# A change to a kernel

A Trainium2 kernel in raw Bass. Each change is traced through the code before it is run; then its result is given, and at the end why.

## The inputs

From the reference program:

~~~python
kernel_name = 'mk_seq_postln_d1_jaxref_r4_1a34f2'
~~~

The reference program's inputs, by name, type and shape:

~~~text
L0_attn_x: float32 [4, 1024, 256]
L0_attn_Wq: float32 [256, 256]
L0_attn_Wk: float32 [256, 256]
L0_attn_Wv: float32 [256, 256]
L0_attn_Wo: float32 [256, 256]
L0_ffn_ln_w: float32 [256]
L0_ffn_ln_b: float32 [256]
L0_ffn_router_w: float32 [256, 8]
L0_ffn_gate_w: float32 [8, 256, 512]
L0_ffn_up_w: float32 [8, 256, 512]
L0_ffn_down_w: float32 [8, 512, 256]
L0_ffn_sh_gate: float32 [256, 512]
L0_ffn_sh_up: float32 [256, 512]
L0_ffn_sh_down: float32 [512, 256]
~~~

## The kernel

This version passes the check below. Parts that the changes do not touch are left out, as marked.

~~~python
from contextlib import ExitStack
import itertools
import concourse.bass as bass
from concourse import mybir
import numpy as np
F32 = mybir.dt.float32
BF16 = mybir.dt.bfloat16
I32 = mybir.dt.int32
ALU = mybir.AluOpType
ACT = mybir.ActivationFunctionType
X = mybir.AxisListType.X
P = 128
BATCH, SEQ, D = 4, 1024, 256
# ... lines 14 to 16 left out
DC = D // P
BLOCK = 512
BT = BLOCK // P
# ... lines 20 to 34 left out
EXPERTS = 8
# ... lines 36 to 48 left out
    def sb(self, name, shape, dtype=F32):
        return self.ctx.enter_context(self.nc.sbuf_tensor(name, shape, dtype))
# ... lines 51 to 105 left out
    last, previous = {}, {}
    for user in users:
        previous[user] = last.get(bank[user])
        last[bank[user]] = user
# ... lines 110 to 257 left out
def project(nc, io, keep, scratch):
# ... lines 259 to 267 left out
    with ExitStack() as ctx:
        b = Bufs(nc, ctx)
        w_qk = b.sb("w_qk", [P, 2, DC, D])
        w_v = b.sb("w_v", [P, DC, D])
        tables = b.sb("tables", [P, 2, 4, BLOCK])
        x_t = b.sb("x_t", [P, BLOCKS, DC, BLOCK])
# ... lines 274 to 290 left out
        x_cols = io["x_cols"].rearrange("(c p) t -> p c t", p=P)
        block = ctx.enter_context(nc.Block())
        @block.sync
        def _(sp):
# ... lines 295 to 305 left out
            sp.dma_start(w_qk[:, 0], io["Wq"].rearrange("(c p) o -> p c o", p=P)).then_inc(wq_in, 16)
            sp.dma_start(tables[:, 0], io["tables"][:, 0]).then_inc(tables_in[0], 16)
            sp.dma_start(w_v[:], io["Wv"].rearrange("(c p) o -> p c o", p=P)).then_inc(wv_in, 16)
            sp.dma_start(w_qk[:, 1], io["Wk"].rearrange("(c p) o -> p c o", p=P)).then_inc(wk_in, 16)
            load_x(1)
            sp.dma_start(tables[:, 1], io["tables"][:, 1]).then_inc(tables_in[1], 16)
            sp.dma_start(keep["wo_t"][:], io["Wo"].rearrange("(c p) o -> p c o", p=P)).then_inc(wo_in, 16)
# ... lines 313 to 326 left out
        def _(pe):
            def pair(k):
                i, which = k // 2, k % 2
                wait(pe, qk_read, k - 1)
                for e in range(2):
                    for c in range(DC):
                        last = nc.tensor.matmul(qk_ps[:, k % 2, e], w_qk[:, which, c, e * P:(e + 1) * P],
                                                x_t[:, i, c], start=(c == 0), stop=(c == DC - 1))
                last.then_inc(qk_done, 1)
            def values(k):
                i, half = k // 2, k % 2
                wait(pe, v_kept, k - 1)
                for t in range(2):
                    for c in range(DC):
                        at = (2 * half + t) * P
                        last = nc.tensor.matmul(v_ps[:, k % 2, t], x_t[:, i, c, at:at + P], w_v[:, c],
                                                start=(c == 0), stop=(c == DC - 1))
# ... lines 344 to 380 left out
                i, half = k // 2, k % 2
                batch, odd = i // 2, i % 2
                act.wait_ge(v_done, k + 1)
                dst = v_all[:, batch * GROUPS:(batch + 1) * GROUPS, odd * BT + 2 * half:odd * BT + 2 * half + 2]
                nc.scalar.copy(dst.rearrange("p g t e -> p t g e"),
                               v_ps[:, k % 2].rearrange("p t (g e) -> p t g e", g=GROUPS)).then_inc(v_kept, 1)
            for k in range(PAIRS):
                high(k)
                late = k == PAIRS - 1
                for n in values_after[k][:2] if late else values_after[k]:
                    keep_v(n)
                mid(k)
            for n in values_after[PAIRS - 1][2:]:
                keep_v(n)
            m.negate(act, first)
        @block.vector
        def _(dve):
            def turn(k):
                i, which = k // 2, k % 2
                dve.wait_ge(qk_done, k + 1)
                wide = [P, 2, BLOCK]
                cos = tables[:, i % 2, 2 * which].unsqueeze(1).to_broadcast(wide)
                sin = tables[:, i % 2, 2 * which + 1].unsqueeze(1).to_broadcast(wide)
                nc.vector.tensor_tensor(cosed[:, k % 2], qk_ps[:, k % 2], cos, ALU.mult)
                wait(dve, rot_ready, k)
                nc.vector.tensor_tensor(sined_ps[:], qk_ps[:, k % 2], sin, ALU.mult).then_inc(qk_read, 1)
            def add(k):
                dve.wait_ge(qk_read, k + 1)
                wait(dve, rest_ready, k - 1)
                wait(dve, high_ready, k - 1)
                nc.vector.tensor_tensor(rot[:, k % 2, 0], cosed[:, k % 2, 0], sined_ps[:, 1], ALU.subtract)
                nc.vector.tensor_tensor(rot[:, k % 2, 1], cosed[:, k % 2, 1], sined_ps[:, 0],
                                        ALU.add).then_inc(rot_ready, 1)
            for k in range(PAIRS):
                if k == 0:
                    dve.wait_ge(tables_in[0], 16)
                if k == 2:
                    dve.wait_ge(tables_in[1], 16)
                turn(k)
                add(k)
            dve.wait_ge(m.wide_made, 1)
            m.reduce(dve, first, range(m.PIECES))
            m.combine(dve, first)
            m.reduce(dve, second, range(m.EARLY))
        @block.gpsimd
        def _(pool):
            nc.gpsimd.memset(keep["ident"][:], 0.0).then_inc(ident_half, 1)
            pool.wait_ge(ident_half, 1)
            nc.gpsimd.affine_select(out=keep["ident"][:], in_=keep["ident"][:], compare_op=ALU.not_equal, fill=1.0,
                                    base=0, pattern=[[-1, P]], channel_multiplier=1).then_inc(ident_made, 1)
            pool.wait_ge(ident_made, 1)
            m.make_masks(pool)
            def subtract_high(k):
                pool.wait_ge(high_ready, k + 1)
                wait(pool, low_ready, k - 1)
                nc.gpsimd.tensor_tensor(rest[:, k % 2], rot[:, k % 2], parts[:, k % RING, 0],
                                        ALU.subtract).then_inc(rest_ready, 1)
            def subtract_mid(k):
                pool.wait_ge(mid_ready, k + 1)
                nc.gpsimd.tensor_tensor(parts[:, k % RING, 2], rest[:, k % 2], parts[:, k % RING, 1],
                                        ALU.subtract).then_inc(low_ready, 1)
            pool.wait_ge(m.k_ones, 1)
            for k in range(PAIRS):
                subtract_high(k)
                if k:
                    subtract_mid(k - 1)
            subtract_mid(PAIRS - 1)
            pool.wait_ge(low_ready, PAIRS)
            m.split_neg(pool, first)
def rope_tables():
    dim = np.arange(0, DK, 2, dtype=np.float32)
    inv_freq = (np.float32(1.0) / np.power(np.float32(THETA), dim / np.float32(DK))).astype(np.float32)
    angle = np.arange(SEQ, dtype=np.float32)[None, :] * inv_freq[:, None]
    pair = np.arange(P) // GROUP % (DK // 2)
    cos, sin = np.cos(angle)[pair], np.sin(angle)[pair]
    scale = np.float32(DK ** -0.5)
    both = np.stack([cos * scale, sin * scale, cos, sin], axis=1).astype(np.float32)
    return np.ascontiguousarray(both.reshape(P, 4, 2, BLOCK).transpose(0, 2, 1, 3))
def rope_order():
    return [(g * GROUP + h) * DK + 2 * j + e
# ... lines 461 to 475 stand in the diff
        self.heads = b.sb("heads_in", [P, 2, BT, GROUPS, GD])
        self.heads_t = b.sb("heads_t", [P, DC, BLOCK])
        self.x1 = b.sb("x1", [P, 2, BT, D])
        self.xf = b.sb("xf", [P, BT, D])
        self.xf_t = b.sb("xf_t", [P, 2, DC, BLOCK])
        self.row = b.sb("row", [P, 2, BT, RECORD])
        self.stats = b.sb("stats", [P, BT, 6])
        self.moments = b.sb("moments", [P, BT, 2])
        self.var_eps = b.sb("var_eps", [P, BT])
        self.rstd = b.sb("rstd", [P, BT])
        self.minus_half = b.sb("minus_half", [P, BT])
        self.top = b.sb("top", [P, BT])
        self.score = b.sb("score", [P, 2, BT])
        self.is_top = b.sb("is_top", [P, BT, EXPERTS])
        self.candidate = b.sb("candidate", [P, BT, EXPERTS])
        self.number = b.sb("number", [P, BT, EXPERTS])
        self.number_i = b.sb("number_i", [P, BT, EXPERTS], I32)
        self.first = b.sb("first", [P, BT])
        self.chosen = b.sb("chosen", [P, BT, EXPERTS])
        self.chosen_bf = b.sb("chosen_bf", [P, BT + 1, EXPERTS], BF16)
        self.rank = b.sb("rank", [P, BT, EXPERTS])
        self.place = b.sb("place", [P, BT])
        self.place_i = b.sb("place_i", [P, 2, BT], I32)
        self.rank_now = b.sb("rank_now", [P, BT])
        self.counts = b.sb("counts", [P, EXPERTS])
        self.before = b.sb("before", [P, P], BF16)
        self.ones = b.sb("ones", [P, P], BF16)
        self.token_i = b.sb("token_i", [P, BT], I32)
        self.token = b.sb("token", [P, 2, BT])
        self.tail_row = b.sb("tail_row", [P, RECORD])
        self.tail_token_i = b.sb("tail_token_i", [P, 1], I32)
        self.lane_i = b.sb("lane_i", [P, EXPERTS], I32)
        self.slot_i = b.sb("slot_i", [P, SLOTS], I32)
        self.ones_e = b.sb("ones_e", [P, EXPERTS])
        self.ffn_in, self.small_in = b.sem("ffn_in"), b.sem("small_in")
        self.res_in = [b.sem("res_in0"), b.sem("res_in1")]
        self.heads_in = [b.sem("heads_in0"), b.sem("heads_in1")]
        self.const_step, self.vec_const = b.sem("const_step"), b.sem("vec_const")
        self.heads_turned, self.heads_t_kept = b.sem("heads_turned"), b.sem("heads_t_kept")
        self.wo_done, self.x1_made, self.xf_made = b.sem("wo_done"), b.sem("x1_made"), b.sem("xf_made")
        self.xf_turned, self.xf_t_kept = b.sem("xf_turned"), b.sem("xf_t_kept")
        self.routed, self.chosen_made, self.ranked, self.placed = (
            b.sem("routed"), b.sem("chosen_made"), b.sem("ranked"), b.sem("placed"))
        self.moments_made, self.rstd_made = b.sem("moments_made"), b.sem("rstd_made")
        self.pool_step = b.sem("pool_step")
        self.top_made, self.tanh_made, self.score_made, self.row_made, self.token_made = (
            b.sem("top_made"), b.sem("tanh_made"), b.sem("score_made"), b.sem("row_made"), b.sem("token_made"))
        self.rows_scattered = [b.sem("rows_scattered0"), b.sem("rows_scattered1")]
        self.sums_scattered = [b.sem("sums_scattered0"), b.sem("sums_scattered1")]
        self.front_step, self.up_done, self.added = b.sem("front_step"), b.sem("up_done"), b.sem("added")
        self.dve_stood, self.pool_stood = b.sem("dve_stood"), b.sem("pool_stood")
        self.front_ps = self.route_ps = None
    def load(self, sp, i, batch, odd):
        wait(sp, self.xf_made, i - 1)
        wait(sp, self.heads_turned, i - 1)
        sp.dma_start(self.res[:, odd], self.x_blocks[i]).then_inc(self.res_in[odd], 16)
        for g in range(GROUPS):
            sp.dma_start(self.heads[:, odd, :, g], self.scratch["heads"][batch * GROUPS + g, odd].rearrange(
                "p (t e) -> p t e", t=BT)).then_inc(self.heads_in[odd], 16)
    def turn_heads(self, pe, i, batch, odd):
        nc = self.nc
        pe.wait_ge(self.heads_in[odd], 16 * GROUPS * (batch + 1))
        wait(pe, self.xf_t_kept, i)
        for c in range(DC):
            for t in range(BT):
                last = nc.tensor.transpose(
                    self.front_ps[:, c, t * P:(t + 1) * P],
                    self.heads[:, odd, t, 2 * c:2 * c + 2].rearrange("p g e -> p (g e)"), self.ident[:])
        last.then_inc(self.heads_turned, 1)
    def times_wo(self, pe, i, batch, odd, tiles=range(BT)):
        nc = self.nc
        pe.wait_ge(self.heads_t_kept, i + 1)
        for t in tiles:
            for c in range(DC):
                last = nc.tensor.matmul(self.front_ps[:, t // 2, t % 2 * D:(t % 2 + 1) * D],
                                        self.heads_t[:, c, t * P:(t + 1) * P], self.wo_t[:, c],
                                        start=(c == 0), stop=(c == DC - 1))
        if t == BT - 1:
            last.then_inc(self.wo_done, 1)
    def turn_xf(self, pe, i, batch, odd):
        nc = self.nc
        pe.wait_ge(self.xf_made, i + 1)
        for c in range(DC):
            for t in range(BT):
                last = nc.tensor.transpose(self.front_ps[:, c, t * P:(t + 1) * P],
                                           self.xf[:, t, c * P:(c + 1) * P], self.ident[:])
        last.then_inc(self.xf_turned, 1)
    def route(self, pe, i, batch, odd):
# ... lines 564 to 573 stand in the diff
        nc = self.nc
        pe.wait_ge(self.chosen_made, i + 1)
        out = self.route_ps[:, self.RANKS:self.RANKS + (BT + 1) * EXPERTS].rearrange("p (t e) -> p t e", e=EXPERTS)
        nc.tensor.matmul(out, self.before[:], self.chosen_bf[:], start=True, stop=False)
        for t in range(BT):
            last = nc.tensor.matmul(out[:, t + 1:], self.ones[:], self.chosen_bf[:, t].unsqueeze(1).to_broadcast(
                [P, BT - t, EXPERTS]), start=False, stop=(t == BT - 1))
        last.then_inc(self.ranked, 1)
    def keep_heads(self, act, copy, i, batch, odd):
        act.wait_ge(self.heads_turned, i + 1)
        wait(act, self.wo_done, i)
        copy(self.heads_t[:], self.front_ps[:]).then_inc(self.heads_t_kept, 1)
    def keep_xf(self, act, copy, i, batch, odd):
        act.wait_ge(self.xf_turned, i + 1)
        wait(act, self.up_done, BT * (i - 1))
        copy(self.xf_t[:, odd], self.front_ps[:]).then_inc(self.xf_t_kept, 1)
    def make_tanh(self, act, i, batch, odd):
        nc = self.nc
        act.wait_ge(self.top_made, i + 1)
        nc.scalar.activation(self.score[:, 0], self.top[:], ACT.Tanh, scale=0.5).then_inc(self.tanh_made, 1)
    def scale_rows(self, act, i, batch, odd):
        nc = self.nc
        act.wait_ge(self.score_made, i + 1)
        wait(act, self.rows_scattered[odd], 16 * BT * batch)
        for t in range(BT):
            last = nc.scalar.activation(self.row[:, odd, t, :D], self.xf[:, t], ACT.Copy, scale=self.score[:, 1, t:t + 1])
        last.then_inc(self.row_made, 1)
    def link(self, dve, i, instruction):
        self.n += 1
        instruction.then_inc(self.front_step, 1)
        dve.wait_ge(self.front_step, self.VEC_STEPS * i + self.n)
    def take_moments(self, dve, i, source):
        nc = self.nc
        for t in range(BT):
            last = nc.vector.bn_stats(self.stats[:, t], source[:, t])
        self.link(dve, i, last)
        stand(dve, self.dve_stood)
        for t in range(BT):
            last = nc.vector.bn_aggr(self.moments[:, t], self.stats[:, t])
        last.then_inc(self.moments_made, 1)
    def add_heads(self, dve, i, batch, odd):
        nc = self.nc
        self.n = 0
        dve.wait_ge(self.wo_done, i + 1)
        dve.wait_ge(self.res_in[odd], 16 * (batch + 1))
        self.link(dve, i, nc.vector.tensor_tensor(
            self.res[:, odd].rearrange("p t d -> p (t d)"), self.front_ps[:].rearrange("p c n -> p (c n)"),
            self.res[:, odd].rearrange("p t d -> p (t d)"), ALU.add))
        wait(dve, self.rstd_made, 2 * i)
        self.take_moments(dve, i, self.res[:, odd])
    def norm_first(self, dve, i, batch, odd):
        nc = self.nc
        dve.wait_ge(self.rstd_made, 2 * i + 1)
        wait(dve, self.added, BT * (i - 1))
        for t in range(BT):
            last = nc.vector.tensor_scalar(self.x1[:, odd, t], self.res[:, odd, t], self.moments[:, t, 0:1],
                                           self.rstd[:, t:t + 1], ALU.subtract, ALU.mult)
        self.link(dve, i, last)
        self.take_moments(dve, i, self.x1[:, odd])
    def scale_second(self, dve, i, batch, odd):
        nc = self.nc
        dve.wait_ge(self.rstd_made, 2 * i + 2)
        wait(dve, self.row_made, i)
        for t in range(BT):
            last = nc.vector.scalar_tensor_tensor(self.xf[:, t], self.x1[:, odd, t], self.moments[:, t, 0:1], self.ln_w[:],
                                                  ALU.subtract, ALU.mult)
        self.link(dve, i, last)
    def shift_second(self, dve, i, batch, odd):
        nc = self.nc
        for t in range(BT):
            last = nc.vector.scalar_tensor_tensor(self.xf[:, t], self.xf[:, t], self.rstd[:, t:t + 1], self.ln_b[:],
                                                  ALU.mult, ALU.add)
        last.then_inc(self.xf_made, 1)
    def choose(self, dve, i, batch, odd):
# ... lines 648 to 654 stand in the diff
        self.link(dve, i, nc.vector.tensor_tensor(self.is_top[:], logits, self.top[:].unsqueeze(2).to_broadcast(wide), ALU.is_ge))
        self.link(dve, i, nc.vector.scalar_tensor_tensor(self.candidate[:], self.is_top[:], -float(EXPERTS), self.number[:],
                                               ALU.mult, ALU.add))
        self.link(dve, i, nc.vector.tensor_reduce(self.first[:], self.candidate[:], X, ALU.min))
        self.link(dve, i, nc.vector.tensor_scalar(self.first[:], self.first[:], float(EXPERTS), None, ALU.add))
        self.link(dve, i, nc.vector.tensor_tensor(self.chosen[:], self.number[:], self.first[:].unsqueeze(2).to_broadcast(wide),
                                        ALU.is_equal))
        wait(dve, self.ranked, i)
        nc.vector.tensor_copy(self.chosen_bf[:, :BT], self.chosen[:]).then_inc(self.chosen_made, 1)
        wait(dve, self.rows_scattered[odd], 16 * BT * batch)
        nc.vector.tensor_copy(self.row[:, odd, :, D], self.token[:, odd]).then_inc(self.token_made, 1)
    def make_score(self, dve, i, batch, odd):
        nc = self.nc
        dve.wait_ge(self.tanh_made, i + 1)
        wait(dve, self.row_made, i)
        nc.vector.tensor_scalar(self.score[:, 1], self.score[:, 0], 0.5, 0.5, ALU.mult, ALU.add).then_inc(self.score_made, 1)
    def find_place(self, dve, i, batch, odd):
        nc = self.nc
        dve.wait_ge(self.ranked, i + 1)
        wide = [P, BT, EXPERTS]
        ranks = self.route_ps[:, self.RANKS:self.RANKS + (BT + 1) * EXPERTS].rearrange("p (t e) -> p t e", e=EXPERTS)
        self.link(dve, i, nc.vector.tensor_tensor(self.rank[:], ranks[:, :BT],
                                        self.counts[:].unsqueeze(1).to_broadcast(wide), ALU.add))
        self.link(dve, i, nc.vector.tensor_tensor(self.counts[:], self.counts[:], ranks[:, BT], ALU.add))
        self.link(dve, i, nc.vector.tensor_tensor(self.rank[:], self.rank[:], self.chosen[:], ALU.mult))
        self.link(dve, i, nc.vector.tensor_reduce(self.rank_now[:], self.rank[:], X, ALU.add))
        self.link(dve, i, nc.vector.scalar_tensor_tensor(self.place[:], self.first[:], float(REGION), self.rank_now[:],
                                               ALU.mult, ALU.add))
        wait(dve, self.rows_scattered[odd], 16 * BT * batch)
        wait(dve, self.sums_scattered[odd], 16 * BT * batch)
        nc.vector.tensor_copy(self.place_i[:, odd], self.place[:]).then_inc(self.placed, 1)
        dve.wait_ge(self.token_made, i + 1)
        self.link(dve, i, nc.vector.tensor_scalar(self.token[:, odd], self.token[:, odd], float(2 * BLOCK), None, ALU.add))
        while self.n < self.VEC_STEPS:
            self.link(dve, i, nc.vector.tensor_copy(self.place[:, :1], self.place[:, 1:2]))
    def make_rstd(self, pool, i, which):
        nc = self.nc
        k = 2 * i + which
        pool.wait_ge(self.moments_made, k + 1)
        stand(pool, self.pool_stood)
        nc.gpsimd.tensor_scalar(self.var_eps[:], self.moments[:, :, 1], EPS, None, ALU.add).then_inc(self.pool_step, 1)
        pool.wait_ge(self.pool_step, k + 1)
        nc.gpsimd.tensor_tensor(self.rstd[:], self.var_eps[:], self.minus_half[:], ALU.pow).then_inc(self.rstd_made, 1)
    def make_consts(self, pool):
        nc = self.nc
        nc.gpsimd.memset(self.minus_half[:], -0.5).then_inc(self.const_step, 1)
        nc.gpsimd.memset(self.ones[:], 1.0).then_inc(self.const_step, 1)
        nc.gpsimd.memset(self.before[:], 1.0).then_inc(self.const_step, 1)
        nc.gpsimd.iota(self.number_i[:], pattern=[[0, BT], [1, EXPERTS]], base=0,
                       channel_multiplier=0).then_inc(self.const_step, 1)
        nc.gpsimd.iota(self.token_i[:], pattern=[[P, BT]], base=0, channel_multiplier=1).then_inc(self.const_step, 1)
        nc.gpsimd.iota(self.tail_token_i[:], pattern=[[0, 1]], base=TOKENS, channel_multiplier=1).then_inc(self.const_step, 1)
        nc.gpsimd.iota(self.lane_i[:], pattern=[[REGION, EXPERTS]], base=0, channel_multiplier=1).then_inc(self.const_step, 1)
        nc.gpsimd.iota(self.slot_i[:], pattern=[[1, SLOTS]], base=0, channel_multiplier=0).then_inc(self.const_step, 1)
# ... lines 709 to 715 stand in the diff
                                pattern=[[1, P]], channel_multiplier=-1).then_inc(self.const_step, 1)
        pool.wait_ge(self.const_step, self.CONSTS)
    def start_vector(self, dve):
        nc = self.nc
        nc.vector.memset(self.counts[:], 0.0).then_inc(self.vec_const, 1)
        nc.vector.memset(self.chosen_bf[:], 0.0).then_inc(self.vec_const, 1)
        dve.wait_ge(self.vec_const, 2)
        dve.wait_ge(self.const_step, self.CONSTS)
        dve.wait_ge(self.small_in, 16 * 3)
        for odd in range(2):
            nc.vector.tensor_scalar(self.token[:, odd], self.token_i[:], float(odd * BLOCK), None,
                                    ALU.add).then_inc(self.vec_const, 1)
# ... lines 728 to 734 stand in the diff
        sp.dma_start(self.sh_up[:], io["sh_up"].rearrange("(c p) n -> p c n", p=P)).then_inc(self.ffn_in, 16)
def attend(nc, io, keep, scratch):
    ident, v_all, m, f = keep["ident"], keep["v_all"], keep["maxima"], keep["front"]
    OPEN = {"turn_heads": (UNITS - 2, 8), "times_wo": (UNITS - 2, 9), "norm": (UNITS - 1, 0), "scale": (UNITS - 1, 3),
            "turn_xf": (UNITS - 1, 7), "route": (UNITS - 1, 9)}
    RING = Unit.RING
    steps, places = m.steps, m.places
    STEPS = len(steps)
    DIAGONAL = [s for s, (c, mt, _) in enumerate(steps) if mt >= BT * c]
    k_stack, q_stack, normed = m.k_stack, m.q_stack, m.normed
    with ExitStack() as ctx:
        b = Bufs(nc, ctx)
        probs = b.sb("probs", [P, RING, GROUP, BLOCK])
        v_ones = b.sb("v_ones", [P, RING, SEQ_TILES, GROUP, 2 * DK])
        out_t = b.sb("out_t", [P, 2, BLOCK])
        recip = b.sb("recip", [P, 2, BT, GROUP])
        heads_out = b.sb("heads_out", [P, 2, BT, GROUP, DK])
        scores_ps = b.ps("scores_ps", [P, 2, 2, BLOCK])
        out_ps = b.ps("out_ps", [P, BLOCK])
        v_filled, v_grouped = b.sem("v_filled"), b.sem("v_grouped")
        scores_done, exp_done, masked = b.sem("scores_done"), b.sem("exp_done"), b.sem("masked")
        pv_done, out_copied = b.sem("pv_done"), b.sem("out_copied")
        out_turned, recip_done = b.sem("out_turned"), b.sem("recip_done")
        heads_stored = [b.sem("heads_stored0"), b.sem("heads_stored1")]
        pool_stood = m.pool_stood
        f.front_ps, f.route_ps = m.max_ps[:, :DC], m.max_ps[:, 0]
        block = ctx.enter_context(nc.Block())
        @block.sync
        def _(sp):
            def load(u):
                if not u.exists():
                    return
                wait(sp, scores_done, 2 * STEPS * (u.i - 2))
                m.load(sp, u, range(m.STACK_DMAS))
            def store_heads(u, c):
                if isinstance(u.i, int) and u.i < 0:
                    return
                sp.wait_ge(normed, 2 * u.i + c + 1)
                sp.dma_start(scratch["heads"][u.i, c],
                             heads_out[:, c].rearrange("p t h d -> p (t h d)")).then_inc(heads_stored[c], 16)
            def step(u):
                load(u.ahead(2))
                store_heads(u.ahead(-1), 1)
                store_heads(u, 0)
                m.send_neg(sp, u.ahead(1))
                if u.i == GROUPS + 2:
                    for c in range(2):
                        sp.wait_ge(heads_stored[c], 16 * GROUPS)
                    f.load_shared(sp)
                    f.load(sp, 0, 0, 0)
                    f.load(sp, 1, 0, 1)
            each_unit(step)
            store_heads(Unit.number(UNITS - 1), 1)
            for c in range(2):
                sp.wait_ge(heads_stored[c], 16 * UNITS)
        @block.tensor
        def _(pe):
            def score(u, s, pair):
                c, mt, n0 = steps[s]
                if s == 0 and pair == 0:
                    pe.wait_ge(m.neg_loaded, 16 * PARTS * (u.i + 1))
                wait(pe, exp_done, 2 * (STEPS * u.i + s) + pair - 1)
                for k in range(2):
                    h = 2 * pair + k
                    last = nc.tensor.matmul(scores_ps[:, pair, k, n0:],
                                            k_stack[:ROWS_MAX, u.slot, h, mt * P:(mt + 1) * P],
                                            q_stack[:ROWS_MAX, u.slot, h, c * BLOCK + n0:(c + 1) * BLOCK],
                                            start=True, stop=True)
                last.then_inc(scores_done, 1)
            def times_v(u, s):
                if isinstance(u.i, int) and u.i < 0:
                    return
                c, mt, n0 = steps[s]
                if s == 0:
                    pe.wait_ge(v_grouped, u.i + 1)
                if mt == 0:
                    wait(pe, out_copied, 2 * u.i + c)
                if s in DIAGONAL:
                    pe.wait_ge(masked, len(DIAGONAL) * u.i + DIAGONAL.index(s) + 1)
                else:
# ... lines 815 to 971 left out
def feed(nc, io, keep, scratch, out):
# ... lines 973 to 975 left out
    sh_gate, sh_up, x1, xf_t, place_i = f.sh_gate, f.sh_up, f.x1, f.xf_t, f.place_i
# ... lines 977 to 983 left out
    with ExitStack() as ctx:
# ... lines 985 to 1011 left out
        front_ps = b.ps("front_ps", [P, DC, BLOCK])
# ... lines 1013 to 1029 left out
        f.front_ps, f.route_ps = front_ps, hidden_ps
        block = ctx.enter_context(nc.Block())
        gate_copied, up_copied, act_stood = b.sem("gate_copied"), b.sem("up_copied"), b.sem("act_stood")
        gate_now = f.heads[:].rearrange("p o t g e -> p o (t g e)").rearrange("p o (c n) -> p o c n", c=DC)
        up_now = f.res[:].rearrange("p o t d -> p o (t d)").rearrange("p o (c n) -> p o c n", c=DC)
# ... lines 1035 to 1040 left out
        def _(sp):
            sp.dma_start(sh_down[:], io["sh_down"].rearrange("(c p) n -> p c n", p=P)).then_inc(down_in, 16)
# ... lines 1043 to 1080 left out
        def _(pe):
            def gate(i, n, odd):
                pe.wait_ge(xf_t_kept, i + 1)
                wait(pe, silu_made, IC * i + n - 1)
                for c in range(DC):
                    last = nc.tensor.matmul(gate_ps[:, n % 2], sh_gate[:, c, n * P:(n + 1) * P], xf_t[:, odd, c],
                                            start=(c == 0), stop=(c == DC - 1))
                last.then_inc(gate_done, 1)
            def up(i, n, odd):
                wait(pe, hidden_made, IC * i + n - 1)
                for c in range(DC):
                    last = nc.tensor.matmul(up_ps[:, n % 2], sh_up[:, c, n * P:(n + 1) * P], xf_t[:, odd, c],
                                            start=(c == 0), stop=(c == DC - 1))
# ... lines 1094 to 1108 left out
            def turn_rows(j):
# ... lines 1110 to 1116 left out
                for c in range(DC):
# ... lines 1118 to 1120 left out
            def expert_gate(j):
# ... lines 1122 to 1126 left out
                for n in range(IC):
                    for c in range(DC):
                        last = nc.tensor.matmul(gate_ps[:, j % 2, n * P:(n + 1) * P],
                                                gate_now[:, j % 2, c, n * P:(n + 1) * P],
                                                rows_t[:, j % 2, c * P:(c + 1) * P],
                                                start=(c == 0), stop=(c == DC - 1))
                last.then_inc(gate_done, 1)
            def expert_up(j):
# ... lines 1135 to 1138 left out
                for n in range(IC):
                    for c in range(DC):
                        last = nc.tensor.matmul(up_ps[:, j % 2, n * P:(n + 1) * P],
                                                up_now[:, j % 2, c, n * P:(n + 1) * P],
                                                rows_t[:, j % 2, c * P:(c + 1) * P],
                                                start=(c == 0), stop=(c == DC - 1))
# ... lines 1145 to 1203 left out
        def _(act):
# ... lines 1205 to 1223 left out
            def load_weights(e):
                for name in ("gate", "up"):
                    act.dma_start(keep[name][:, e], io[f"{name}_w"][e].rearrange(
                        "(c p) n -> p c n", p=P)).then_inc(keep["weights_in"], 16)
            def load_down(e):
                act.dma_start(keep["down"][:, e], io["down_w"][e].rearrange("(c p) n -> p c n", p=P)).then_inc(
# ... lines 1230 to 1451 left out
def layer(nc, io, out):
    scratch = {
        "qk": [nc.dram_tensor(f"{n}_parts", [UNITS, PARTS, GD, SEQ], BF16).ap() for n in "qk"],
        "heads": nc.dram_tensor("heads_rows", [UNITS, 2, P, BT * GD], F32).ap(),
        "rows": nc.dram_tensor("expert_rows", [EXPERTS * REGION, RECORD], F32).ap(),
        "sums": nc.dram_tensor("expert_sums", [EXPERTS * REGION, D], F32).ap(),
    }
    with ExitStack() as ctx:
        b = Bufs(nc, ctx)
        keep = {
            "ident": b.sb("ident", [P, P]),
            "wo_t": b.sb("wo_t", [P, DC, D]),
# ... lines 1464 to 1470 left out
        keep["gate"] = b.sb("gate_sb", [P, EXPERTS, DC, INNER])
        keep["up"] = b.sb("up_sb", [P, EXPERTS, DC, INNER])
# ... lines 1473 to 1475 left out
        with ExitStack() as banks_ctx:
            keep["maxima"].max_ps = Bufs(nc, banks_ctx).ps("max_ps", [P, Maxima.BANKS, BLOCK])
            project(nc, io, keep, scratch)
            keep["front"] = Front(nc, io, keep, scratch, b)
            attend(nc, io, keep, scratch)
        feed(nc, io, keep, scratch, out)
_INPUTS = {
    "x": "L0_attn_x", "Wq": "L0_attn_Wq", "Wk": "L0_attn_Wk", "Wv": "L0_attn_Wv", "Wo": "L0_attn_Wo",
    "ln_w": "L0_ffn_ln_w", "ln_b": "L0_ffn_ln_b", "router_w": "L0_ffn_router_w", "gate_w": "L0_ffn_gate_w",
# ... lines 1485 to 1487 left out
def kernel(**inputs):
# ... lines 1489 to 1501 left out
    io = {name: nc.dram_tensor(f"in_{name}", a.shape, mybir.dt.from_np(a.dtype), kind="ExternalInput").ap()
          for name, a in arrays.items()}
    out = nc.dram_tensor("out", [TOKENS + P, D], F32, kind="ExternalOutput").ap()
    layer(nc, io, out)
    result = run_bass_kernel_spmd(nc, [{f"in_{name}": a for name, a in arrays.items()}], core_ids=[0])
    return result.results[0]["out"][:TOKENS].reshape(shape)
~~~

## The check

Each version is built for the chip and then run in the instruction-level simulator with its race detector on. The run must end, and the outputs must be finite and agree with the reference within bounds. A version can fail by a data race, a semaphore race, a deadlock, NaN or inf, wrong values, a read of memory that it has not written, or a refusal by the build. The simulator fills memory that was never written with NaN and refuses most reads of bytes that still belong to an earlier tile. The race detector takes semaphore waits and drains, with what follows from them, as order. Queue order serves between TensorE's matmuls and transposes, except in the row-tile case below; on another engine it does not order a compute instruction's write after an earlier compute instruction's read, whatever the distance. It also counts as data races, when nothing orders them, two engines on one PSUM bank and 32-partition quadrant, reads included; two matmuls from different row tiles of one tiling mode into one bank and quadrant; and two Pool instructions in which different Q7 cores both read or both write the same 16 partitions, the cores being counted from each operand's start partition. A wait on an engine's compute instruction covers its earlier compute instructions. Most reads of SBUF or PSUM bytes last written under another tensor's name are refused, padding included.

## Change 1, to the kernel above

~~~diff
--- before.py
+++ after.py
@@ -461,15 +461,17 @@
             for e in range(2) for g in range(GROUPS) for j in range(DK // 2) for h in range(GROUP)]
 class Front:
     RANKS = P
-    VEC_STEPS = 16
-    CONSTS = 14
+    QUAD = 32
+    VEC_STEPS = 17
+    CONSTS = 15
     def __init__(self, nc, io, keep, scratch, b):
         self.nc, self.io, self.scratch, self.ident, self.wo_t = nc, io, scratch, keep["ident"], keep["wo_t"]
         self.x_blocks = io["x"].rearrange("(n t p) d -> n p t d", t=BT, p=P)
         self.n = 0
         self.sh_gate = b.sb("sh_gate_sb", [P, DC, INNER])
         self.sh_up = b.sb("sh_up_sb", [P, DC, INNER])
-        self.router = b.sb("router_sb", [P, DC, EXPERTS])
+        self.router = b.sb("router_sb", [P, DC, self.QUAD])
+        self.logits = b.sb("logits", [P, BT, self.QUAD])
         self.ln_w = b.sb("ln_w_sb", [P, D])
         self.ln_b = b.sb("ln_b_sb", [P, D])
         self.res = b.sb("res", [P, 2, BT, D])
@@ -564,10 +566,11 @@
         nc = self.nc
         pe.wait_ge(self.xf_t_kept, i + 1)
         wait(pe, self.placed, i)
-        for t in range(BT):
-            for c in range(DC):
-                last = nc.tensor.matmul(self.route_ps[:, t * EXPERTS:(t + 1) * EXPERTS],
-                                        self.xf_t[:, odd, c, t * P:(t + 1) * P], self.router[:, c],
+        for c in range(DC):
+            tokens = self.xf_t[:, odd, c].rearrange("p (t n) -> p t n", t=BT)
+            for q in range(0, P, self.QUAD):
+                last = nc.tensor.matmul(self.route_ps[q:q + self.QUAD, :P].rearrange("p (t n) -> p t n", t=BT),
+                                        self.router[:, c], tokens[:, :, q:q + self.QUAD],
                                         start=(c == 0), stop=(c == DC - 1))
         last.then_inc(self.routed, 1)
     def count_ranks(self, pe, i, batch, odd):
@@ -648,7 +651,8 @@
         nc = self.nc
         dve.wait_ge(self.routed, i + 1)
         wait(dve, self.tanh_made, i)
-        logits = self.route_ps[:, :BT * EXPERTS].rearrange("p (t e) -> p t e", e=EXPERTS)
+        self.link(dve, i, nc.vector.transpose(self.logits[:].rearrange("p t q -> p (t q)"), self.route_ps[:, :P]))
+        logits = self.logits[:, :, :EXPERTS]
         wide = [P, BT, EXPERTS]
         nc.vector.tensor_reduce(self.top[:], logits, X, ALU.max).then_inc(self.top_made, 1)
         dve.wait_ge(self.top_made, i + 1)
@@ -709,7 +713,8 @@
         nc.gpsimd.memset(self.ones_e[:], 1.0).then_inc(self.const_step, 1)
         nc.gpsimd.memset(self.tail_row[:], 0.0).then_inc(self.const_step, 1)
         nc.gpsimd.memset(self.row[:], 0.0).then_inc(self.const_step, 1)
-        pool.wait_ge(self.const_step, 11)
+        nc.gpsimd.memset(self.router[:], 0.0).then_inc(self.const_step, 1)
+        pool.wait_ge(self.const_step, 12)
         nc.gpsimd.tensor_copy(self.tail_row[:, D:D + 1], self.tail_token_i[:]).then_inc(self.const_step, 1)
         nc.gpsimd.tensor_copy(self.number[:], self.number_i[:]).then_inc(self.const_step, 1)
         nc.gpsimd.affine_select(out=self.before[:], in_=self.before[:], compare_op=ALU.is_gt, fill=0.0, base=0,
@@ -728,7 +733,8 @@
         dve.wait_ge(self.vec_const, 4)
     def load_shared(self, sp):
         io = self.io
-        sp.dma_start(self.router[:], io["router_w"].rearrange("(c p) n -> p c n", p=P)).then_inc(self.small_in, 16)
+        sp.wait_ge(self.const_step, self.CONSTS)
+        sp.dma_start(self.router[:, :, :EXPERTS], io["router_w"].rearrange("(c p) n -> p c n", p=P)).then_inc(self.small_in, 16)
         sp.dma_start(self.ln_w[:], io["ln_w"].partition_broadcast(P)).then_inc(self.small_in, 16)
         sp.dma_start(self.ln_b[:], io["ln_b"].partition_broadcast(P)).then_inc(self.small_in, 16)
         sp.dma_start(self.sh_gate[:], io["sh_gate"].rearrange("(c p) n -> p c n", p=P)).then_inc(self.ffn_in, 16)
~~~

### Trace

1. Hunks in order.
 - Constants: `QUAD = 32`, `VEC_STEPS` 16 to 17, `CONSTS` 14 to 15. `router` grows to [128, 2, 32]; new `logits` is [128, 4, 32].
 - `route`: the router becomes the stationary operand and tokens the moving one. Output goes to `route_ps[q:q+32, :128]` for q = 0, 32, 64, 96.
 - `choose`: a linked `nc.vector.transpose` from PSUM into `logits`; later reads use `logits[:, :, :8]`.
 - `make_consts`: a memset of `router`; the inner wait goes from 11 to 12.
 - `load_shared`: SP waits for `const_step` at `CONSTS`; the DMA fills 8 of each 32 columns.

2. Index arithmetic of `route`. Stationary `self.router[:, c]` is [128, 32], so K = 128 and M = 32. Moving `tokens[:, :, q:q+32]` is [128, 4, 32], so N = 128. The output view is [32, 4, 32]. Hence partition q+e, column 32t+n holds the logit of expert e for token 128t+q+n. At c=0, q=0: tokens 0–31, 128–159, 256–287, 384–415. At q=96: tokens 96–127 of each tile. The inner K chunk is x columns c·128 onward in both operands, the same pairing as before. Shapes agree.

3. Does the transpose give back the layout that `choose` wants? The Trainium skill's VectorE page says the DVE transposes 32×32 blocks independently, giving a 4×4 grid of blocks and not one 128×128 transpose. Block (q, t) thus yields `logits[q+n, t, e]` from `route_ps[q+e, 32t+n]`: partition q+n, tile t, expert e. That is token 128t + (q+n), the old meaning of partition and tile. A full 128×128 transpose would have been wrong; the block form is exactly what is needed. Source and destination are both [128, 128] F32, the source in PSUM, which VectorE may read. The output is contiguous in SBUF.

4. Accumulation in PSUM. The loop runs c outer, q inner: c=0 issues four `start=True` matmuls, and c=1 issues four that accumulate. Four groups are open in one bank at once; does a later start spoil an earlier one? The PSUM page of the Trainium skill states that `first_mm` clears the bank on only the 32-partition quadrants the matmul writes, and that groups in different quadrants of one bank are independent. Each q is one whole quadrant, so start at q=32 leaves the bits of q=0 set. With M=32 no partial quadrant is left. The suspicion fails.

5. Tiling legality. Output start partitions 0, 32, 64, 96 are the column tile positions the TensorE page lists. All contractions span 128 rows from partition 0, so these are one row tile and different column tiles; the row-tile hazard does not arise. Every matmul stays within columns 0–127 of one bank.

6. Collision with the rank columns: `RANKS = P`, so ranks use columns 128 to 167, while logits now reach 127 where they reached 31. They abut without overlap. `count_ranks(i)` opens with `start=True` on the same bank, clearing bits and not data, and waits on `chosen_made` i+1, which follows the transpose. `route(i+1)` has `wait(pe, self.placed, i+1)`, and `placed` comes after the DVE reads of `route_ps` in `choose` and `find_place` for block i. In attend, `route_ps` is `max_ps[:, 0]`, under `front_ps[:, 0]`; `route` waits `xf_t_kept`, which `keep_xf` raises after copying it. Other users of `hidden_ps` columns 32–127 in feed, if any, stand in lines left out.

7. Unwritten bytes. The transpose reads all 128 partitions × 128 columns. Rows q+8 to q+31 come from router columns 8–31. Those columns are written by `nc.gpsimd.memset(self.router[:], 0.0)` under the name `router`, so the products are finite zeros. `logits` is written whole by the transpose before its first read.

8. Memset against the router DMA. `sp.wait_ge(self.const_step, self.CONSTS)` precedes the DMA. Increments by count: minus_half 1, ones 2, before 3, number_i 4, token_i 5, tail_token_i 6, lane_i 7, slot_i 8, ones_e 9, tail_row 10, row 11, router 12; the inner wait 12 covers all of them. Then tail copy 13, number copy 14, affine_select 15 = `CONSTS`. The totals match, so neither a short count nor an early pass is possible. All increments come from Pool.

9. Can the new SP wait hang? SP stops at `u.i == GROUPS + 2` until Pool finishes `make_consts`. `make_consts` itself waits on nothing but `const_step`. Where Pool calls it in attend is in lines left out. By then SP has issued `load(u.ahead(2))`, `store_heads` for this unit and the one before, and `send_neg(u.ahead(1))`, so Pool has work supplied past this unit. A cycle would need Pool to call `make_consts` only after later SP work. No printed line shows that, and this stays the main unseen risk.

10. Router availability to PE. `start_vector` waits `small_in` at 48, the three DMAs, before the DVE work; `xf_made` follows from DVE, then `xf_turned`, `xf_t_kept`, and `route`. The router DMA and, through it, the memset are ordered before the matmul reads.

11. Step counting on `front_step`. add_heads 1, its moments 2, norm_first 3, its moments 4, scale_second 5, transpose 6, is_top 7, candidate 8, first 9, first+8 10, chosen 11, rank 12, counts 13, rank 14, rank_now 15, place 16, token 17. That equals `VEC_STEPS = 17`, so the filler loop makes no trips. For i=0 the transpose waits 6; for i=1 it waits 17+6 = 23, after 17 + 6 increments. The last block follows the same form.

12. DVE neighbours. After the transpose, `link` waits on it, so `tensor_reduce` reads finished data. The next block's transpose rewrites `logits`: its old readers are the reduce, waited through `top_made`, and `is_top`, linked. `is_top` now has two SBUF inputs, both starting at partition 0, so the different-quadrant case does not occur.

13. Space: `router` gains 192 bytes and `logits` 512 bytes per partition. The total cannot be formed from the printed lines; the growth is small. The DMA destination steps within partitions only, with dim 0 the partition.

14. Weighing. No fault was found on the printed lines. The riskiest new access is the transpose reading padded rows of PSUM, closed by the router memset with SP's wait for `CONSTS`. The remaining doubts are the position of `make_consts` and unseen uses of `hidden_ps`. The forecast is a pass.

Verdict before the run: it passes the check (chance of passing: 80 in 100).

### Result

The version passed the check. It also gave the right result on a Trainium2 chip.

## Why change 1 passed

A near version failed with a data race:

~~~text
RaceCondition: Single-core race (core 0)
READ(res) without proper synchronization with prior op WRITE(res) which is DVE instruction #1061, but this READ is only synchronized with DVE instructions through #1060.
Prior Instruction I-14568 : DVE TensorTensor wait:S[res_in1]>=16 out=[dt.float32@res_set+1024:[[2048, 128], [1, 1024]]] in=[dt.float32@front_ps_set:[[1024, 128], [1, 1024]], dt.float32@res_set+1024:[[2048, 128], [1, 1024]]] op=AluOpType.add  update:S[front_step]++1
Current Instruction I-14571 : DVE BNStats wait:S[rstd_made]>=2 out=[dt.float32@stats_set:[[24, 128], [1, 6]]] in=[dt.float32@res_set+1024:[[2048, 128], [1, 256]]] 
~~~

From that version to this one:

~~~diff
--- before.py
+++ after.py
@@ -463,5 +463,5 @@
     RANKS = P
     QUAD = 32
-    VEC_STEPS = 16
+    VEC_STEPS = 17
     CONSTS = 15
     def __init__(self, nc, io, keep, scratch, b):
~~~

The easiest place to break is the count of linked steps. `link` waits for `self.VEC_STEPS * i + self.n`, so by the code `VEC_STEPS` must equal the `link` calls per block. The old block makes 16: add, statistics, first norm, statistics, scale, then eleven routing steps. The linked `nc.vector.transpose` makes 17, and `VEC_STEPS = 17` matches it.

The near version kept 16. The filler loop `while self.n < self.VEC_STEPS` can only add steps, so block 0 still raised `front_step` to 17. In block 1 the first link waited for 16 · 1 + 1 = 17, already met before the add's own increment, the 18th, arrived.

The message names that pair: the `TensorTensor` waiting on `res_in1`, writing `res`, and the `BNStats` reading `res` after `rstd_made`>=2, which is `wait(dve, self.rstd_made, 2 * i)` at i = 1. Queue order does not make a same-engine read-after-write safe: the message shows it, and the Trainium skill's VectorE page says that the drain after each DVE op does not make it safe and that a semaphore does. With 17 the wait is for 18.

The new layout also holds. The transpose works on 32×32 blocks, each quadrant's accumulation group has its own bits, and the `router` memset fills the padding columns. The result passed in the simulator and on a chip.

The trace in hindsight. Step 11 decided the case: its 17 links, and 17 + 6 = 23 for the transpose of block 1, recount correctly; the near version has the same 17 links and lacked only `VEC_STEPS = 17`. It showed the equality without saying what a short count would do, and step 14 named the padded rows as riskiest instead. Step 9 rested on left-out lines for where Pool calls `make_consts`, and step 6 left other uses of `hidden_ps` open. The result settles both for this version: the new SP wait does not hang, and no conflict on the wider logits columns was reported.

To carry over. When a change adds an instruction chained through a cumulative semaphore wait, recount the steps per iteration against the constant that multiplies the iteration number; a constant too small lets the second iteration's waits pass on the first one's increments.
